# A change to a kernel

A Trainium2 kernel in raw Bass. Each change is traced through the code before it is run; then its result is given, and at the end why.

## The inputs

From the reference program:

~~~python
kernel_name = 'mk_conv_preact_d1_conv_nhwc384_839e98'
_drawn_inputs = setup_inputs
def setup_inputs(seed: int = 0):
    np.random.seed(seed)
    _w = jnp.asarray
    def _rec_inputs():
        import jax
        import jax.numpy as jnp
        _gk = jax.random.key(seed)
        x = -0.000357 + 1 * jax.random.normal(jax.random.fold_in(_gk, 1), (16, 56, 56, 384), jnp.float32)
        return x
    x = _rec_inputs()
    def _L0_conv_setup():
        import jax, jax.numpy as jnp
        import numpy as np
        WS = 7
        HEADS = 12
        HEAD_DIM = 32
        EMBED = 384
        SHIFTED = True
        DISP = WS // 2
        N = WS * WS
        NEG = float('-inf')
        def _shift_masks():
            ul = np.zeros((N, N), np.float32)
            ul[-DISP * WS:, :-DISP * WS] = NEG
            ul[:-DISP * WS, -DISP * WS:] = NEG
            lr = np.zeros((WS, WS, WS, WS), np.float32)
            lr[:, -DISP:, :, :-DISP] = NEG
            lr[:, :-DISP, :, -DISP:] = NEG
            lr = lr.reshape(N, N)
            return (ul, lr)
        def _rel_indices():
            idx = np.array([[x, y] for x in range(WS) for y in range(WS)])
            rel = idx[None, :, :] - idx[:, None, :] + WS - 1
            return rel
        key = jax.random.key(seed)
        k1, k2, k3, k4, k5 = jax.random.split(key, 5)
        B, H, W = (16, 56, 56)
        x = jax.random.normal(k1, (B, H, W, EMBED), jnp.float32)
        w_qkv = jax.random.normal(k2, (3 * HEADS * HEAD_DIM, EMBED), jnp.float32) * 0.02
        pos_emb = jax.random.normal(k3, (2 * WS - 1, 2 * WS - 1), jnp.float32)
        w_out = jax.random.normal(k4, (EMBED, HEADS * HEAD_DIM), jnp.float32) * 0.02
        b_out = jax.random.normal(k5, (EMBED,), jnp.float32) * 0.02
        return {'x': x, 'w_qkv': w_qkv, 'pos_emb': pos_emb, 'w_out': w_out, 'b_out': b_out}
    _L0_conv_all = _L0_conv_setup()
    _L0_conv_in = {k: v for k, v in _L0_conv_all.items() if k in ('w_qkv', 'pos_emb', 'w_out', 'b_out', )}
    del _L0_conv_all
    return {
        "x": x,
        "L0_conv_w_qkv": _L0_conv_in["w_qkv"],
        "L0_conv_pos_emb": _L0_conv_in["pos_emb"],
        "L0_conv_w_out": _L0_conv_in["w_out"],
        "L0_conv_b_out": _L0_conv_in["b_out"],
    }
def setup_inputs(seed=0):
    import zlib
    import numpy as np
    out = dict(_drawn_inputs(seed))
    spreads = {}
    factors = {'L0_conv_b_out': 2.851}
    for name, (base, spread) in spreads.items():
        noise = np.random.default_rng([zlib.crc32(name.encode()), seed]).standard_normal(out[name].shape)
        drawn = base * np.exp(spread * noise) if base else spread * noise
        out[name] = jnp.asarray(drawn.astype(out[name].dtype))
    for name, factor in factors.items():
        out[name] = (out[name] * factor).astype(out[name].dtype)
    return out
~~~

## The kernel

This version passes the check below. Parts that the changes do not touch are left out, as marked.

~~~python
# ... lines 1 to 4 stand in the diff
B, H, W, C = 16, 56, 56, 384
WS, HEADS, HD = 7, 12, 32
DISP = WS // 2
N = WS * WS
NW = W // WS
ROWS = B * (H // WS)
PAIRS = NW // 2
PT = 2 * N
# ... lines 13 to 15 left out
KC = C // 128
GROUPS = 32
GC = C // GROUPS
EPS = 1e-5
TALL = WS - DISP
BIG = 1e30
SP_, SLABS, ST = 112, 4, 7
HALVES = 2 * SLABS
IMG_ROWS = H // WS
LAST = ROWS // 2 - 1
# ... lines 26 to 33 left out
BIAS_ROWS, MASK_ROWS, MAX_ROWS = (0, 64), (49, 50, 51, 125, 126), (52, 113)
# ... lines 35 to 38 left out
def constants():
# ... lines 40 to 43 left out
    for kind in range(2):
# ... lines 45 to 53 left out
    low, right = tok // WS >= TALL, tok % WS >= TALL
# ... lines 55 to 58 left out
    for at in BIAS_ROWS:
# ... lines 60 to 63 left out
    for at in MAX_ROWS:
# ... lines 65 to 70 left out
        for edge in range(2):
# ... lines 72 to 88 left out
    return np.concatenate([t[n] for n, _ in CONSTS], axis=1)
def need(eng, sem, value):
    if isinstance(value, int) and value <= 0:
        return
    eng.wait_ge(sem, value)
FILL = [([("q", 0)], [("k", 0)], [("q", 1)]),
# ... lines 95 to 97 left out
ROW_UNITS = [u for parts in FILL for part in parts for u in part]
STAT_KINDS = ("mean", "var")
FZ_MEAN, FZ_SPREAD, FZ = 6, 8, 21
# ... lines 101 to 125 stand in the diff
    RMAX = bass.bass_isa.ReduceOp.max
    xt = x.rearrange("b h (e s) c -> b (h e) s c", s=SLABS * ST)
    ctx = ExitStack()
    with ctx:
# ... lines 130 to 164 left out
        bc = sb("bc", [128, 4, N], fp32)
        sx = sb("sx", [SP_, 2, ST, C], fp32)
# ... lines 167 to 216 left out
        s_slab = [sem("slab_loaded_first"), sem("slab_loaded_second")]
        s_bn = sem("slab_measured")
        s_fz = sem("statistics_step")
# ... lines 220 to 223 left out
        s_pj = sem("unit_in_psum")
        s_pjr = sem("unit_taken")
# ... lines 226 to 247 left out
        s_out = sem("output_in_psum")
        s_fin = sem("output_made")
        K_LOW, K_HIGH, Q_HIGH, Q_LOW = range(4)
# ... lines 251 to 267 stand in the diff
            dram = dram_[image]
            split = 2 * WS * na
            pieces = []
            if pair < PAIRS - 1:
                c0 = 2 * WS * pair + DISP
                pieces.append((0, split, dram[bass.ds(row_a, na), c0:c0 + 2 * WS, :]))
                pieces.append((split, PT, dram[bass.ds(row_b, nb), c0:c0 + 2 * WS, :]))
            else:
                c0, k = 2 * WS * pair + DISP, 2 * WS - DISP
                pieces.append((0, k * na, dram[bass.ds(row_a, na), c0:W, :].rearrange("r c f -> c r f")))
                pieces.append((k * na, split, dram[bass.ds(row_a, na), 0:DISP, :].rearrange("r c f -> c r f")))
                pieces.append((split, split + k * nb, dram[bass.ds(row_b, nb), c0:W, :].rearrange("r c f -> c r f")))
                pieces.append((split + k * nb, PT, dram[bass.ds(row_b, nb), 0:DISP, :].rearrange("r c f -> c r f")))
            for a, b, d in pieces:
                t = tile_of[a:b]
                if load:
# ... lines 284 to 298 stand in the diff
            sp.dma_start(cst[:, :], const[:, :]).then_inc(s_const, 16)
            sp.dma_start(wnat[:, :, :], w_qkv.rearrange("(a p) c -> p a c", p=128)).then_inc(s_const, 16)
            sp.dma_start(wonat[:, :, :], w_out.rearrange("(a p) c -> p a c", p=128)).then_inc(s_const, 16)
            sp.dma_start(brow[:, :], b_out.rearrange("(a c) -> a c", a=1)).then_inc(s_const, 16)
            def slab(img, s, b):
                sp.dma_start(sx[:, b, :, :], xt[img, :, s * ST:(s + 1) * ST, :]).then_inc(s_slab[b], 16)
            slab(0, 0, 0)
            slab(0, 1, 1)
            sp.wait_ge(s_init, 1)
            row = 2 * WS - 1
            for r in range(WS):
                windows = bass.AP(pos.tensor, r * row, [[1, WS], [row, WS], [1, WS]])
# ... lines 311 to 322 stand in the diff
            sp.wait_ge(s_bn, SLABS - 1)
            slab(1, 0, 0)
            sp.wait_ge(s_bn, SLABS + 1)
            slab(1, 1, 0)
            def reach(sem, value):
                if not (isinstance(value, int) and value <= 0):
                    sp.wait_ge(sem, value)
                    sp.sem_inc(s_reached, 1)
            def stack_row(b, done_units, free):
                reach(s_pjr, done_units)
                reach(s_st, free)
                for part, (kp, qp) in enumerate(((K_HIGH, Q_HIGH), (K_HIGH, Q_LOW), (K_LOW, Q_HIGH))):
                    to = slice(32 * part, 32 * part + 32)
                    for g in range(4):
# ... lines 337 to 372 stand in the diff
        def _(pool):
            nc.gpsimd.memset(bn[:, :], 0.0).then_inc(s_init, 1)
# ... lines 375 to 384 left out
            def x_low(unit, index, slot, b, c, used):
                pool.wait_ge(s_pjr, unit)
                pool.wait_ge(s_xh, index + 1)
# ... lines 388 to 394 stand in the diff
                need(pool, s_store[j], STORES[j % 4] * n)
                nc.gpsimd.tensor_tensor(xb[:, j, :], xs[:, j // 4, j % 4, :], bout[:, :], ALU.add).then_inc(s_xb, 1)
            for c in range(KC):
                x_low(ROW_FIRST - KC + c + 1, c, c % 2, 0, c, 0)
            for c in range(KC):
                x_low(ROW_FIRST + ROW_UNITS.index(("x", c)) + 1, KC + c, (KC + c) % 2, 1, c, 0)
            pool.wait_ge(s_pjr, 14)
            for j in range(3):
                residual(j, 0, j)
            def split_probabilities(t, x_lows):
                pool.wait_ge(s_rb, t + 1)
                pool.wait_ge(s_xb, min(t + 5, 8 * (LAST + 1)) if isinstance(t, int) else t + 5)
                pool.wait_ge(s_xl, x_lows)
                pool.wait_ge(s_ph, t + 1)
# ... lines 409 to 438 stand in the diff
                act.wait_ge(s_pj, unit)
                if kind == "v":
# ... lines 441 to 447 left out
            def x_high(unit, slot, b, c, used):
                act.wait_ge(s_pjr, unit)
                need(act, s_pj, used)
                nc.scalar.activation(xh[:, b, c, :, 0:N], xn[:, slot, :, :], ACT.Copy).then_inc(s_xh, 1)
            act.wait_ge(s_init, 8)
            for c in range(KC):
                x_high(ROW_FIRST - KC + c + 1, c % 2, 0, c, 0)
            u = ROW_FIRST
            for kind, i in ROW_UNITS:
                if kind == "x":
                    x_high(u + 1, (KC + i) % 2, 1, i, 0)
# ... lines 459 to 490 stand in the diff
                nc.scalar.activation(ath[:, :, :], at_out[:, :, 0:PT], ACT.Copy).then_inc(s_ah, 1)
            def shift_rows(t):
# ... lines 493 to 495 left out
            def probabilities(t):
# ... lines 497 to 502 left out
                for w in range(2):
                    rows = slice(w * PAD, (w + 1) * PAD)
                    e = nc.scalar.activation(
                        ph[rows, :, w * PAD:w * PAD + N].rearrange("p (a h) n -> p a h n", a=2),
# ... lines 507 to 516 stand in the diff
            attended_high(end - 2)
            attended_high(end - 1)
        @block.vector
        def _(dve):
# ... lines 521 to 525 left out
            def measure(slab_slot, groups, done, b=0):
                for g in groups:
                    last = nc.vector.bn_stats(st6[:, slab_slot, g, :], sx[:, b, :, g * GC:(g + 1) * GC])
                if done:
                    last.then_inc(s_bn, 1)
            nc.vector.memset(ps_sa[:, :, :], 0.0).then_inc(s_zero, 1)
            dve.wait_ge(s_slab[0], 16)
            measure(0, range(GROUPS), True)
            dve.wait_ge(s_const, 16 * (4 + 2 * WS))
# ... lines 535 to 554 left out
            for w in range(2):
                cols = slice(w * PAD, w * PAD + N)
                for part, at in ((bhi, 0), (blo, 64)):
                    nc.vector.tensor_copy(bt[at:at + N, :, cols],
                                          part[at:at + N, :].unsqueeze(1).broadcast_to([N, 4, N])).then_inc(s_bias, 1)
# ... lines 560 to 566 left out
            for kind in ("w", "o"):
                for c in range(KC):
                    for a in range(3 if kind == "w" else 1):
# ... lines 570 to 572 left out
                        dve.wait_ge(s_pj, u + 1)
                        nc.vector.tensor_scalar(hi_[:, c, cols], ps_pj[u % 2][:, 0:C], s, None, ALU.mult).then_inc(s_cast, 1)
                        dve.wait_ge(s_cast, u + 1)
                        nc.vector.scalar_tensor_tensor(lo_[:, c, cols], ps_pj[u % 2][:, 0:C], s, hi_[:, c, cols],
                                                       ALU.mult, ALU.subtract).then_inc(s_pjr, 1)
                        u += 1
            dve.wait_ge(s_pj, u + 1)
            nc.vector.tensor_tensor(bc[:, :, :], mask_c, ps_pj[u % 2][:, 0:N].unsqueeze(1).broadcast_to([128, 4, N]),
                                    ALU.add).then_inc(s_pjr, 1)
            u += 1
            dve.wait_ge(s_pj, u + 1)
            nc.vector.tensor_copy(bout[:, :], ps_pj[u % 2][0:PT, 0:C]).then_inc(s_pjr, 1)
            u += 1
            def stat_sums():
                nc.vector.tensor_reduce(red1[:, :], st6[:, :, :, 1:5:3].rearrange("p s g e -> p g s e"), AX.XY,
                                        ALU.add).then_inc(s_fz, 1)
                nc.vector.tensor_reduce(red2[:, :], st6[:, :, :, 2:6:3].rearrange("p s g e -> p g s e"), AX.XY,
                                        ALU.add).then_inc(s_fz, 1)
            def stat_mean(unit, bank):
                dve.wait_ge(s_pj, unit)
                nc.vector.tensor_copy(meanb[:, :], ps_pj[bank][:, 0:GROUPS]).then_inc(s_pjr, 1)
            def stat_after_mean(slot, base, i):
                dve.wait_ge(s_fz, base + 2 + i)
# ... lines 596 to 612 left out
                ins.then_inc(s_fz, 1)
            def stat_var(unit, bank):
                dve.wait_ge(s_pj, unit)
                nc.vector.tensor_scalar(varb[:, :], ps_pj[bank][:, 0:GROUPS], EPS, None, ALU.add).then_inc(s_pjr, 1)
                dve.wait_ge(s_pjr, unit)
                nc.vector.tensor_scalar(rs1[:, :].bitcast(i32), varb[:, :].bitcast(i32), 1, None,
                                        ALU.logical_shift_right).then_inc(s_fz, 1)
            def stat_root(slot, base, i):
                v, y = varb[:, :], rs0[:, :]
                dve.wait_ge(s_fz, base + FZ_SPREAD + 1 + i)
# ... lines 623 to 636 left out
                ins.then_inc(s_fz, 1)
            for s in range(1, SLABS):
                dve.wait_ge(s_slab[s % 2], 16 * (s // 2 + 1))
# ... lines 640 to 643 left out
            dve.wait_ge(s_pjr, u + 1)
# ... lines 645 to 650 left out
            dve.wait_ge(s_slab[0], 16 * 3)
            measure(0, range(GROUPS), True)
            dve.wait_ge(s_fz, FZ)
            def x_norm(unit, bank, index, slot, img, c):
                dve.wait_ge(s_pj, unit)
                need(dve, s_xh, index - 1)
                need(dve, s_xl, index - 1)
                nc.vector.tensor_scalar(xn[:, slot, :, :].rearrange("p w n -> p (w n)"), ps_pj[bank][:, 0:RT],
                                        coef[:, img, c:c + 1], coef[:, img, KC + c:KC + c + 1],
                                        ALU.subtract, ALU.mult).then_inc(s_pjr, 1)
            def low(bank, hi, kind, i, b, p_free, stack_sem, stack_need):
                dve.wait_ge(s_hi, hi)
                if kind == "v":
                    need(dve, s_pv, p_free)
                    nc.vector.tensor_tensor(vl[:, b, i, :, :], ps_pj[bank][:, 0:C].rearrange("p (h d) -> p h d", h=HEADS),
                                            vh[:, b, i, :, 0:HD], ALU.subtract).then_inc(s_pjr, 1)
                else:
                    need(dve, stack_sem, stack_need)
                    hp, lp = (K_HIGH, K_LOW) if kind == "k" else (Q_HIGH, Q_LOW)
                    nc.vector.tensor_tensor(qk[:, lp, i, :], ps_pj[bank][:, 0:RT], qk[:, hp, i, :],
                                            ALU.subtract).then_inc(s_pjr, 1)
            for c in range(KC):
                x_norm(u + 1, u % 2, c, c % 2, 0, c)
                u += 1
            h = 0
            for kind, i in ROW_UNITS:
                if kind == "x":
                    x_norm(u + 1, u % 2, KC + i, (KC + i) % 2, 0, i)
                else:
                    low(u % 2, h + 1, kind, i, 0, 0, None, 0)
# ... lines 681 to 704 stand in the diff
            def attended_low(t):
                dve.wait_ge(s_ah, t + 1)
# ... lines 707 to 717 left out
            def max_columns(part):
                at = MAX_ROWS[part]
# ... lines 720 to 740 left out
            def split_probabilities(t):
                dve.wait_ge(s_ph, t + 1)
# ... lines 743 to 768 stand in the diff
                    between(5)
# ... lines 770 to 800 stand in the diff
            normalize(end - 2)
            output(end - 3, 5)
            split_probabilities(end - 1)
            attended_low(end - 2)
            invert(end - 1)
            normalize(end - 1)
            output(end - 2, 6)
            attended_low(end - 1)
            output(end - 1, 7)
        @block.tensor
        def _(pe):
            mm = nc.tensor.matmul
            def bank_free(unit):
                need(pe, s_pjr, unit - 2)
            pe.wait_ge(s_const, 16 * (4 + 2 * WS))
            u = 0
            for kind in ("w", "o"):
                for c in range(KC):
                    for a in range(3 if kind == "w" else 1):
# ... lines 820 to 823 left out
                        m.then_inc(s_pj, 1)
# ... lines 825 to 827 left out
            mm(ps_pj[u % 2][:, 0:N], const_of("flip", N), bs[0:N, :], start=True, stop=True).then_inc(s_pj, 1)
            u += 1
            bank_free(u + 1)
            mm(ps_pj[u % 2][0:PT, 0:C], const_of("ones", 1)[:, 0:PT], brow[:, :], start=True, stop=True).then_inc(s_pj, 1)
            u += 1
            def stat_unit(kind, unit, bank, fz):
                bank_free(unit)
                pe.wait_ge(s_fz, fz)
                mm(ps_pj[bank][:, 0:GROUPS], const_of("mean_of", SP_), (red1 if kind == "mean" else red4)[:, :],
                   start=True, stop=True).then_inc(s_pj, 1)
# ... lines 838 to 840 left out
            def x_unit(unit, bank, b, c, loaded):
                bank_free(unit)
                pe.wait_ge(s_load[b], loaded)
                for p in range(PAIRS):
                    m = nc.tensor.transpose(ps_pj[bank][:, p * PT:(p + 1) * PT], xs[:, b, p, c * 128:(c + 1) * 128],
                                            perm_in[:, 1 if p == PAIRS - 1 else 0, :])
                m.then_inc(s_pj, 1)
            def project_unit(unit, bank, kind, i, b, x_ready):
# ... lines 849 to 861 left out
                m.then_inc(s_pj, 1)
            for c in range(KC):
                x_unit(u + 1, u % 2, 0, c, LOADS)
                u += 1
            for kind, i in ROW_UNITS:
                if kind == "x":
                    x_unit(u + 1, u % 2, 1, i, LOADS)
# ... lines 869 to 882 stand in the diff
                for hi in range(HH):
                    c, g = divmod(hh * HH + hi, 4)
                    for w in range(2):
                        cols = slice((2 * p + w) * N, (2 * p + w + 1) * N)
                        k_, q_ = stack[0:96, b, g, 0, c, cols], stack[0:96, b, g, 1, c, cols]
# ... lines 888 to 895 stand in the diff
                need(pe, s_tc, t)
                for hh in range(2):
                    m = score_blocks(ps_sa, odd, p, hh, False, start=True, stop=True)
                m.then_inc(s_sa, 1)
            def shift_rows(t):
                pe.wait_ge(s_ml, t + 1)
                need(pe, s_tc, t)
# ... lines 903 to 924 stand in the diff
                    mm(out, ph[:, h, :], v, start=True, stop=False, skip_group_check=True)
                    mm(out[:, 0:HD], ph[:, h, :], vl[:, odd, p, h, :], start=False, stop=False, skip_group_check=True)
                    m = mm(out, pl[:, h, :], v, start=False, stop=True, skip_group_check=True)
                m.then_inc(s_pv, 1)
            def transpose_attended(t, k):
                pe.wait_ge(s_av, t + 1)
                need(pe, s_fin, t)
                for c in range(KC):
                    m = nc.tensor.transpose(at_out[:, c, :],
                                            av[:, 4 * c:4 * c + 4, :].rearrange("p h d -> p (h d)"),
                                            perm_out[:, 1 if k % 4 == PAIRS - 1 else 0, :])
                m.then_inc(s_at, 1)
            def project_out(t):
                pe.wait_ge(s_al, t + 1)
                for c in range(KC):
                    for n_, (a, w) in enumerate(((ath, woh), (ath, wol), (atl, woh))):
# ... lines 941 to 981 stand in the diff
def kernel(x, L0_conv_w_qkv, L0_conv_pos_emb, L0_conv_w_out, L0_conv_b_out):
    import concourse.bacc as bacc
    from concourse.bass_utils import run_bass_kernel_spmd
# ... lines 985 to 989 left out
    out = nc.dram_tensor("out", (B, H, W, C), mybir.dt.float32, kind="ExternalOutput").ap()
# ... lines 991 to 993 left out
~~~

## The check

Each version is built for the chip and then run in the instruction-level simulator with its race detector on. The run must end, and the outputs must be finite and agree with the reference within bounds. A version can fail by a data race, a semaphore race, a deadlock, NaN or inf, wrong values, a read of memory that it has not written, or a refusal by the build. The simulator fills memory that was never written with NaN and refuses most reads of bytes that still belong to an earlier tile.

## Change 1, to the kernel above

~~~diff
--- before.py
+++ after.py
@@ -1,4 +1,5 @@
 from contextlib import ExitStack
+from dataclasses import dataclass
 import numpy as np
 import concourse.bass as bass
 from concourse import mybir
@@ -101,25 +102,57 @@
 MEAN_STEPS, ROOT_STEPS = FZ_SPREAD - 2, FZ - FZ_SPREAD - 1
 BS_MADE, SC_MADE = 13, 17
 BN_AT = [13, 9, 5, 5, 0, 0, 0, 0]
-def step_units(k):
-    first, second, third = FILL[k % 4]
-    return first, second, [("mean", 0)] * (k == 4) + [("var", 0)] * (k == 5) + third
-def all_units(ks):
-    return [u for k in ks for part in step_units(k) for u in part]
-UNITS = len(all_units(range(8)))
+PARTS = IMG_ROWS // 2
+STAT_PART = PARTS - 2
+@dataclass(frozen=True)
+class Tick:
+    image: object
+    part: int
+    @property
+    def n(self):
+        return self.image * PARTS + self.part
+    @property
+    def known(self):
+        return isinstance(self.image, int)
+    @property
+    def first(self):
+        return self.known and self.n == 0
+    @property
+    def last(self):
+        return self.known and self.n == LAST
+    @property
+    def measures(self):
+        return not (self.known and self.image == B - 1)
+    @property
+    def finishes(self):
+        return self.part == STAT_PART and self.measures
+    @property
+    def back(self):
+        return Tick(self.image, self.part - 1) if self.part else Tick(self.image - 1, PARTS - 1)
+    @property
+    def ahead_image(self):
+        return self.image + (self.part + 1) // PARTS
+def step_units(tk, k):
+    first, second, third = ([u for u in part if u[0] != "x" or not tk.last] for part in FILL[k % 4])
+    return first, second, [("mean", 0)] * (k == 4 and tk.finishes) + [("var", 0)] * (k == 5 and tk.finishes) + third
+def units_in(tk, ks=range(8)):
+    return [u for k in ks for part in step_units(tk, k) for u in part]
 PRO_UNITS = 12 + 2 + 2 + 3 + 13
-def unit_at(k, kind, i):
-    return len(all_units(range(k))) + all_units([k]).index((kind, i))
-def x_before(k):
-    return [(k - 1, u, c) for u, c in all_units([k - 1]) if u == "x"] if k else []
-assert not any(u == "x" for u, _ in all_units([7]))
-X_TICK = [next(k for k in range(4) if ("x", c) in all_units([k])) for c in range(KC)]
+IMAGE_UNITS = sum(len(units_in(Tick(0, part))) for part in range(PARTS))
+def units_before(tk):
+    return PRO_UNITS + tk.image * IMAGE_UNITS + sum(len(units_in(Tick(tk.image, part))) for part in range(tk.part))
+def unit_at(tk, k, kind, i):
+    return len(units_in(tk, range(k))) + units_in(tk, [k]).index((kind, i))
+def x_before(tk, k):
+    return [(k - 1, u, c) for u, c in units_in(tk, [k - 1]) if u == "x"] if k else []
+assert not any(u == "x" for u, _ in units_in(Tick(0, 0), [7]))
+X_TICK = [next(k for k in range(4) if ("x", c) in units_in(Tick(0, 0), [k])) for c in range(KC)]
 ROW_FIRST = PRO_UNITS - 13
-def v_unit(n, odd, p):
-    if isinstance(n, int) and n == 0 and odd == 0:
+def v_unit(tk, odd, p):
+    if tk.first and odd == 0:
         return ROW_FIRST + ROW_UNITS.index(("v", p))
-    k = (0 if odd else 4) + (2 if p < 2 else 3)
-    return PRO_UNITS + UNITS * (n if odd else n - 1) + unit_at(k, "v", p)
+    k, by = (0 if odd else 4) + (2 if p < 2 else 3), tk if odd else tk.back
+    return units_before(by) + unit_at(by, k, "v", p)
 def build(nc, x, w_qkv, pos, w_out, b_out, const, y):
     fp32, f16, bf16, i32 = mybir.dt.float32, mybir.dt.float16, mybir.dt.bfloat16, mybir.dt.int32
     ALU, ACT, AX = mybir.AluOpType, mybir.ActivationFunctionType, mybir.AxisListType
@@ -251,17 +284,17 @@
         STACK = 12 * 16
         LOADS = (2 * 3 + 4) * 16
         STORES = [32, 32, 32, 64]
-        def unit_count(n, k, kind, i):
-            return PRO_UNITS + UNITS * n + unit_at(k, kind, i) + 1
-        def hi_index(n, k, kind, i):
-            before = 10 + 20 * n + 10 * (k // 4)
+        def unit_count(tk, k, kind, i):
+            return units_before(tk) + unit_at(tk, k, kind, i) + 1
+        def hi_index(tk, k, kind, i):
+            before = 10 + 20 * tk.n + 10 * (k // 4)
             return before + [u for u in ROW_UNITS if u[0] != "x"].index((kind, i))
-        def x_units(n, k, c):
-            return 6 + 6 * n + 3 * (k // 4) + c
-        def x_free(n, odd):
-            if isinstance(n, int) and n == 0 and not odd:
+        def x_units(tk, k, c):
+            return 6 + 6 * tk.n + 3 * (k // 4) + c
+        def x_free(tk, odd):
+            if tk.first and not odd:
                 return ROW_FIRST + ROW_UNITS.index(("v", PAIRS - 1)) + 1
-            return unit_count(n if odd else n - 1, 3 if odd else 7, "v", PAIRS - 1)
+            return unit_count(tk if odd else tk.back, 3 if odd else 7, "v", PAIRS - 1)
         def move_row(eng, dram_, tile_of, sems, pair, load, at):
             na, nb = TALL, DISP
             image, row_a, row_b = at
@@ -284,15 +317,15 @@
                     eng.dma_start(t, d).then_inc(sems, 16)
                 else:
                     eng.dma_start(d, t).then_inc(sems, 16)
-        def rows_of(n, odd):
-            first = 2 * WS * (n & 3) + WS * odd
-            after = 2 * WS * ((n + 1) & 3) if odd else first + WS
-            return (n >> 2) & (B - 1), first + DISP, after
-        def bias_kind(n, odd, pair):
+        def rows_of(tk, odd):
+            first = 2 * WS * tk.part + WS * odd
+            after = 2 * WS * ((tk.part + 1) % PARTS) if odd else first + WS
+            return tk.image, first + DISP, after
+        def ahead(tk):
+            return Tick(tk.ahead_image, (tk.part + 1) % PARTS)
+        def bias_kind(tk, odd, pair):
             edge = 1 if pair == PAIRS - 1 else 0
-            if not odd:
-                return edge
-            return (((n & 3) + 1) >> 2) * 2 + edge
+            return (2 if odd and tk.part == PARTS - 1 else 0) + edge
         block = ctx.enter_context(nc.Block())
         @block.sync
         def _(sp):
@@ -311,12 +344,12 @@
                 for at in (0, 64):
                     q = at + r * WS
                     sp.dma_start(bn[q:q + WS, :].rearrange("p (r c) -> p r c", r=WS), windows).then_inc(s_const, 16)
-            def load_row(n, odd):
-                at = rows_of(n, odd)
+            def load_row(tk, odd):
+                at = rows_of(tk, odd)
                 for p in range(PAIRS):
                     move_row(sp, x, xs[:, odd, p, :], s_load[odd], p, True, at)
-            load_row(0, 0)
-            load_row(0, 1)
+            load_row(Tick(0, 0), 0)
+            load_row(Tick(0, 0), 1)
             for s in range(2, SLABS):
                 sp.wait_ge(s_bn, s - 1)
                 slab(0, s, s % 2)
@@ -337,36 +370,39 @@
                         sp.dma_start(stack[to, b, g, :, :, :],
                                      qk[32 * g:32 * g + 32, kp:qp + 1:qp - kp, :, :]).then_inc(s_stack[b], 16)
             stack_row(0, ROW_FIRST + ROW_UNITS.index(("k", KC - 1)) + 1, 0)
-            def step(n, first=False, last=False):
+            def step(tk):
+                n = tk.n
                 for k in range(8):
                     odd, p, t = k // 4, k % 4, 8 * n + k
-                    if p == 0 and not last:
+                    if p == 0 and not tk.last:
                         reach(s_xb, 8 * n + 4 * odd + 4)
-                        reach(s_pj, ROW_FIRST + 13 if first and odd else
-                             (ROW_FIRST if first else unit_count(n - 1, 4 * odd + X_TICK[2], "x", 2)))
-                        load_row(n + 1, odd)
-                    if p == 2 and not (last and odd):
-                        stack_row(1 - odd, unit_count(n, 4 * odd + 1, "k", 2), 8 * n + 4 * odd)
-                    if k == 5 and not last:
-                        m = n + 2
+                        reach(s_pj, ROW_FIRST + 13 if tk.first and odd else
+                             (ROW_FIRST if tk.first else unit_count(tk.back, 4 * odd + X_TICK[2], "x", 2)))
+                        load_row(ahead(tk), odd)
+                    if p == 2 and not (tk.last and odd):
+                        stack_row(1 - odd, unit_count(tk, 4 * odd + 1, "k", 2), 8 * n + 4 * odd)
+                    if k == 5 and tk.measures:
                         reach(s_bn, SLABS + 2 + n)
-                        slab_at = (m & 3) * ST
-                        img = ((m >> 2) + 1) & (B - 1)
-                        sp.dma_start(sx[:, 0, :, :], xt[img, :, bass.ds(slab_at, ST), :]).then_inc(s_slab[0], 16)
-                    if not (first and k < 3):
-                        store(t - 3, n, k - 3)
-            def store(t, n, j):
+                        slab_at = ((tk.part + 2) % PARTS) * ST
+                        img = (tk.image + (tk.part + 2) // PARTS + 1) & (B - 1)
+                        sp.dma_start(sx[:, 0, :, :], xt[img, :, slab_at:slab_at + ST, :]).then_inc(s_slab[0], 16)
+                    if not (tk.first and k < 3):
+                        store(t - 3, tk, k - 3)
+            def store(t, tk, j):
                 reach(s_fin, t + 1)
                 if j < 0:
-                    n, j = n - 1, j + 8
-                at = rows_of(n, j // 4)
+                    tk, j = tk.back, j + 8
+                at = rows_of(tk, j // 4)
                 move_row(sp, y, xb[:, j, :], s_store[j], j % 4, False, at)
-            step(0, first=True)
-            with nc.sync.Fori(1, LAST) as n:
-                step(n)
-            step(LAST, last=True)
+            def image(m):
+                for part in range(PARTS):
+                    step(Tick(m, part))
+            image(0)
+            with nc.sync.Fori(1, B - 1) as m:
+                image(m)
+            image(B - 1)
             for j in range(5, 8):
-                store(8 * LAST + j, LAST, j)
+                store(8 * LAST + j, Tick(B - 1, PARTS - 1), j)
             for j in range(8):
                 sp.wait_ge(s_store[j], STORES[j % 4] * (LAST + 1))
         @block.gpsimd
@@ -388,7 +424,7 @@
                 need(pool, s_pj, used)
                 nc.gpsimd.tensor_tensor(xl[:, b, c, :, 0:N], xn[:, slot, :, :], xh[:, b, c, :, 0:N],
                                         ALU.subtract).then_inc(s_xl, 1)
-            def residual(t, n, j, first=False):
+            def residual(t, n, j):
                 if j >= 8:
                     n, j = n + 1, j - 8
                 pool.wait_ge(s_load[j // 4], LOADS * (n + 1))
@@ -409,30 +445,34 @@
                 need(pool, s_pv, t)
                 nc.gpsimd.tensor_tensor(pl[PAD:, :, PAD:PAD + N], pf[PAD:, :, :], ph[PAD:, :, PAD:PAD + N],
                                         ALU.subtract).then_inc(s_pl[1], 1)
-            def x_lows(n, k):
-                for at, kind, c in x_before(k):
+            def x_lows(tk, k):
+                for at, kind, c in x_before(tk, k):
                     odd = at // 4
-                    x_low(unit_count(n, at, kind, c), x_units(n, at, c), (odd + c) % 2, odd, c, x_free(n, odd))
-            def step(n, first=False, last=False):
+                    x_low(unit_count(tk, at, kind, c), x_units(tk, at, c), (odd + c) % 2, odd, c, x_free(tk, odd))
+            def step(tk):
+                n = tk.n
                 for k in range(8):
                     t = 8 * n + k
-                    if not (last and k >= 4):
-                        x_lows(n, k)
-                    if not (last and k + 3 >= 8):
-                        residual(t + 3, n, k + 3, first)
-                    if not (first and k < 1):
-                        split_probabilities(t - 1, n * 6 + 6 + sum(len(x_before(i)) for i in range(min(k + 1, 4) if last else k + 1)))
+                    if not (tk.last and k >= 4):
+                        x_lows(tk, k)
+                    if not (tk.last and k + 3 >= 8):
+                        residual(t + 3, n, k + 3)
+                    if not (tk.first and k < 1):
+                        split_probabilities(t - 1, n * 6 + 6 + sum(len(x_before(tk, i)) for i in range(min(k + 1, 4) if tk.last else k + 1)))
                         pool.wait_ge(s_pl[1], t)
                     pool.wait_ge(s_tc, t + 1)
                     nc.gpsimd.tensor_tensor(
                         rb[:, :, :, :], tq[:, :, :].unsqueeze(2).broadcast_to([128, 2, HH, N]),
                         const_of("own_head").unsqueeze(1).unsqueeze(3).broadcast_to([128, 2, HH, N]),
                         ALU.mult).then_inc(s_rb, 1)
-            step(0, first=True)
-            with nc.gpsimd.Fori(1, LAST) as n:
-                step(n)
-            step(LAST, last=True)
-            split_probabilities(8 * (LAST + 1) - 1, 6 * LAST + 9)
+            def image(m):
+                for part in range(PARTS):
+                    step(Tick(m, part))
+            image(0)
+            with nc.gpsimd.Fori(1, B - 1) as m:
+                image(m)
+            image(B - 1)
+            split_probabilities(8 * (LAST + 1) - 1, 6 * LAST + 6)
         @block.scalar
         def _(act):
             def high(unit, kind, i, b, p_free, stack_sem, stack_need, bank):
@@ -459,32 +499,32 @@
                 else:
                     high(u + 1, kind, i, 0, 0, None, 0, u % 2)
                 u += 1
-            def units(n, k, part):
-                base = PRO_UNITS + UNITS * n
+            def units(tk, k, part):
+                base, n = units_before(tk), tk.n
                 odd = k // 4
-                for kind, i in step_units(k)[part]:
-                    j = unit_at(k, kind, i)
+                for kind, i in step_units(tk, k)[part]:
+                    j = unit_at(tk, k, kind, i)
                     if kind not in STAT_KINDS and kind != "x":
                         high(base + j + 1, kind, i, 1 - odd, 8 * n + 4 * odd - 4 + i + 1,
                              s_stack[odd], STACK * (n + 1), j % 2)
-            def x_highs(n, k):
-                for at, kind, c in x_before(k):
+            def x_highs(tk, k):
+                for at, kind, c in x_before(tk, k):
                     odd = at // 4
-                    x_high(unit_count(n, at, kind, c), (odd + c) % 2, odd, c, x_free(n, odd))
-            def step(n, first=False, last=False):
+                    x_high(unit_count(tk, at, kind, c), (odd + c) % 2, odd, c, x_free(tk, odd))
+            def step(tk):
                 for k in range(8):
-                    t = 8 * n + k
-                    if not (first and k < 3):
+                    t = 8 * tk.n + k
+                    if not (tk.first and k < 3):
                         attended_high(t - 3)
-                    if not (last and k >= 4):
-                        units(n, k, 0)
-                        x_highs(n, k)
-                        units(n, k, 1)
-                    if not (first and k < 1):
+                    if not (tk.last and k >= 4):
+                        units(tk, k, 0)
+                        x_highs(tk, k)
+                        units(tk, k, 1)
+                    if not (tk.first and k < 1):
                         probabilities(t - 1)
                     shift_rows(t)
-                    if not (last and k >= 4):
-                        units(n, k, 2)
+                    if not (tk.last and k >= 4):
+                        units(tk, k, 2)
             def attended_high(t):
                 act.wait_ge(s_at, t + 1)
                 need(act, s_out, t)
@@ -507,10 +547,13 @@
                         ps_st[rows, :, 0:HH * N].rearrange("p a (h n) -> p a h n", h=HH), ACT.Exp, scale=sc[rows, 0:1])
                 e.then_inc(s_ph, 1)
             act.wait_ge(s_pre, SC_MADE)
-            step(0, first=True)
-            with nc.scalar.Fori(1, LAST) as n:
-                step(n)
-            step(LAST, last=True)
+            def image(m):
+                for part in range(PARTS):
+                    step(Tick(m, part))
+            image(0)
+            with nc.scalar.Fori(1, B - 1) as m:
+                image(m)
+            image(B - 1)
             end = 8 * (LAST + 1)
             attended_high(end - 3)
             probabilities(end - 1)
@@ -681,24 +724,24 @@
                     h += 1
                 u += 1
             assert u == PRO_UNITS
-            def units(n, k, part, first):
-                base, odd = PRO_UNITS + UNITS * n, k // 4
-                for kind, i in step_units(k)[part]:
-                    j = unit_at(k, kind, i)
+            def units(tk, k, part):
+                base, odd, n = units_before(tk), k // 4, tk.n
+                for kind, i in step_units(tk, k)[part]:
+                    j = unit_at(tk, k, kind, i)
                     if kind == "x":
                         if i == 0:
-                            dve.wait_ge(s_fz, FZ * (n + 1))
-                        x_norm(base + j + 1, j % 2, x_units(n, k, i), (odd + i) % 2, (n + 1) >> 2, i)
+                            dve.wait_ge(s_fz, FZ * (tk.ahead_image + 1))
+                        x_norm(base + j + 1, j % 2, x_units(tk, k, i), (odd + i) % 2, tk.ahead_image, i)
                     elif kind == "mean":
                         stat_mean(base + j + 1, j % 2)
                     elif kind == "var":
                         stat_var(base + j + 1, j % 2)
                     else:
-                        low(j % 2, hi_index(n, k, kind, i) + 1, kind, i, 1 - odd,
+                        low(j % 2, hi_index(tk, k, kind, i) + 1, kind, i, 1 - odd,
                             8 * n + 4 * odd - 4 + i + 1, s_stack[odd], STACK * (n + 1))
-            def logits(t, n, k):
+            def logits(t, tk, k):
                 dve.wait_ge(s_sa, t + 1)
-                bias = bc[:, bias_kind(n, k // 4, k % 4), :]
+                bias = bc[:, bias_kind(tk, k // 4, k % 4), :]
                 nc.vector.tensor_tensor(lg[:, :, :, :], ps_sa[:, :, 0:HH * N].rearrange("p a (h n) -> p a h n", h=HH),
                                         bias.unsqueeze(1).unsqueeze(1).broadcast_to([128, 2, HH, N]),
                                         ALU.add).then_inc(s_lg, 1)
@@ -743,26 +786,26 @@
                 need(dve, s_pv, t)
                 nc.vector.tensor_tensor(pl[0:PAD, :, 0:N], pf[0:PAD, :, :], ph[0:PAD, :, 0:N],
                                         ALU.subtract).then_inc(s_pl[0], 1)
-            def step(n, first=False, last=False):
-                measured = 0
+            def step(tk):
+                measured, n = 0, tk.n
                 steps = iter([(stat_after_mean, i) for i in range(MEAN_STEPS)] + [(stat_root, i) for i in range(ROOT_STEPS)])
                 def between(since=4):
-                    if last or k < since:
+                    if not tk.finishes or k < since:
                         return
                     f, i = next(steps, (None, 0))
                     if f:
                         if f is stat_after_mean and i == 0:
-                            dve.wait_ge(s_pjr, unit_count(n, 4, "mean", 0))
-                        f(((n + 1) >> 2) + 1, FZ * (n + 1), i)
+                            dve.wait_ge(s_pjr, unit_count(tk, 4, "mean", 0))
+                        f(tk.image + 1, FZ * (tk.image + 1), i)
                 for k in range(8):
                     t = 8 * n + k
-                    logits(t, n, k)
+                    logits(t, tk, k)
                     maxima(t, k)
-                    if not (last and k >= 4):
-                        units(n, k, 0, first)
-                    if not (first and k < 3):
+                    if not (tk.last and k >= 4):
+                        units(tk, k, 0)
+                    if not (tk.first and k < 3):
                         attended_low(t - 3)
-                    if not last and k == 4:
+                    if tk.finishes and k == 4:
                         dve.wait_ge(s_bn, SLABS + 2 + n)
                         stat_sums()
                     maxima_by_window(t, k)
@@ -770,31 +813,34 @@
                     maxima_high(t)
                     between(5)
                     maxima_low(t)
-                    if not (first and k < 2):
+                    if not (tk.first and k < 2):
                         invert(t - 2)
-                    if not (first and k < 2):
+                    if not (tk.first and k < 2):
                         normalize(t - 2)
-                    if not (last and k >= 4):
-                        units(n, k, 1, first)
-                    if not last and k == 0:
+                    if not (tk.last and k >= 4):
+                        units(tk, k, 1)
+                    if tk.measures and k == 0:
                         dve.wait_ge(s_slab[0], 16 * (4 + n))
-                    if not last and BN_AT[k]:
-                        measure((n + 1) & 3, range(measured, measured + BN_AT[k]), measured + BN_AT[k] == GROUPS)
+                    if tk.measures and BN_AT[k]:
+                        measure((tk.part + 1) % PARTS, range(measured, measured + BN_AT[k]), measured + BN_AT[k] == GROUPS)
                         measured += BN_AT[k]
                     between(5)
-                    if not (first and k < 3):
+                    if not (tk.first and k < 3):
                         output(t - 3, k - 3)
                     between(5)
-                    if not (first and k < 1):
+                    if not (tk.first and k < 1):
                         split_probabilities(t - 1)
-                    if not (last and k >= 4):
-                        units(n, k, 2, first)
+                    if not (tk.last and k >= 4):
+                        units(tk, k, 2)
                     between()
                     between()
-            step(0, first=True)
-            with nc.vector.Fori(1, LAST) as n:
-                step(n)
-            step(LAST, last=True)
+            def image(m):
+                for part in range(PARTS):
+                    step(Tick(m, part))
+            image(0)
+            with nc.vector.Fori(1, B - 1) as m:
+                image(m)
+            image(B - 1)
             end = 8 * (LAST + 1)
             attended_low(end - 3)
             invert(end - 2)
@@ -869,14 +915,14 @@
                 else:
                     project_unit(u + 1, u % 2, kind, i, 0, KC)
                 u += 1
-            def units(n, k, part, last):
-                base, odd = PRO_UNITS + UNITS * n, k // 4
-                for kind, i in step_units(k)[part]:
-                    j = unit_at(k, kind, i)
+            def units(tk, k, part):
+                base, odd, n = units_before(tk), k // 4, tk.n
+                for kind, i in step_units(tk, k)[part]:
+                    j = unit_at(tk, k, kind, i)
                     if kind == "x":
-                        x_unit(base + j + 1, j % 2, odd, i, LOADS * (n + (1 if last else 2)))
+                        x_unit(base + j + 1, j % 2, odd, i, LOADS * (n + 2))
                     elif kind in STAT_KINDS:
-                        stat_unit(kind, base + j + 1, j % 2, FZ * (n + 1) + (2 if kind == "mean" else FZ_MEAN))
+                        stat_unit(kind, base + j + 1, j % 2, FZ * (tk.image + 1) + (2 if kind == "mean" else FZ_MEAN))
                     else:
                         project_unit(base + j + 1, j % 2, kind, i, 1 - odd, 6 * n + 6 + 3 * odd)
             def score_blocks(out, b, p, hh, transposed, **flags):
@@ -888,8 +934,8 @@
                         a, r = (k_, q_) if transposed else (q_, k_)
                         m = mm(out[w * PAD:w * PAD + N, hh, hi * N:(hi + 1) * N], a, r, **flags)
                 return m
-            def scores(t, n, k):
-                odd, p = k // 4, k % 4
+            def scores(t, tk, k):
+                odd, p, n = k // 4, k % 4, tk.n
                 if p == 0:
                     pe.wait_ge(s_stack[odd], STACK * (n + 1))
                 need(pe, s_lg, t)
@@ -903,22 +949,22 @@
                 for hh in range(2):
                     m = mm(rows_out[:, hh, :], mt[:, hh, :], eb[:, :], start=True, stop=True)
                 m.then_inc(s_tp, 1)
-            def transposed_scores(t, n, k):
+            def transposed_scores(t, tk, k):
                 odd, p = k // 4, k % 4
                 pe.wait_ge(s_rb, t + 1)
                 need(pe, s_ph, t)
-                kind = bias_kind(n, odd, p)
+                kind = bias_kind(tk, odd, p)
                 for hh in range(2):
                     out = ps_st[:, hh, 0:HH * N]
                     mm(out, bt[:, kind, :], rb[:, hh, :, :].rearrange("p h n -> p (h n)"),
                        start=True, stop=False, skip_group_check=True)
                     m = score_blocks(ps_st, odd, p, hh, True, start=False, stop=True, skip_group_check=True)
                 m.then_inc(s_st, 1)
-            def attend(t, n, k):
+            def attend(t, tk, k):
                 odd, p = k // 4, k % 4
                 for w in range(2):
                     pe.wait_ge(s_pl[w], t + 1)
-                pe.wait_ge(s_pjr, v_unit(n, odd, p) + 1)
+                pe.wait_ge(s_pjr, v_unit(tk, odd, p) + 1)
                 need(pe, s_av, t)
                 for h in range(HEADS):
                     out, v = pv_out[:, h, :], vh[:, odd, p, h, :]
@@ -941,41 +987,44 @@
                         m = mm(ps_post[0:PT, 0:C], a[:, c, :], w[:, c, :], start=c == 0 and n_ == 0,
                                stop=c == KC - 1 and n_ == 2)
                 m.then_inc(s_out, 1)
-            def back(n, k, lag):
-                return (n, k - lag) if k >= lag else (n - 1, k - lag + 8)
-            def step(n, first=False, last=False):
+            def back(tk, k, lag):
+                return (tk, k - lag) if k >= lag else (tk.back, k - lag + 8)
+            def step(tk):
                 for k in range(8):
-                    t = 8 * n + k
-                    scores(t, n, k)
-                    if not (first and k < 3):
+                    t = 8 * tk.n + k
+                    scores(t, tk, k)
+                    if not (tk.first and k < 3):
                         transpose_attended(t - 3, k - 3 + 8)
-                    if not (last and k >= 4):
-                        units(n, k, 0, last)
-                    if not (first and k < 2):
-                        attend(t - 2, *back(n, k, 2))
-                    if not (last and k >= 4):
-                        units(n, k, 1, last)
-                    if not (first and k < 1):
-                        transposed_scores(t - 1, *back(n, k, 1))
-                    if not (first and k < 3):
+                    if not (tk.last and k >= 4):
+                        units(tk, k, 0)
+                    if not (tk.first and k < 2):
+                        attend(t - 2, *back(tk, k, 2))
+                    if not (tk.last and k >= 4):
+                        units(tk, k, 1)
+                    if not (tk.first and k < 1):
+                        transposed_scores(t - 1, *back(tk, k, 1))
+                    if not (tk.first and k < 3):
                         project_out(t - 3)
                     shift_rows(t)
-                    if not (last and k >= 4):
-                        units(n, k, 2, last)
+                    if not (tk.last and k >= 4):
+                        units(tk, k, 2)
+            def image(m):
+                for part in range(PARTS):
+                    step(Tick(m, part))
             pe.wait_ge(s_init, 8)
             pe.wait_ge(s_zero, 1)
             pe.wait_ge(s_bias, 7)
-            step(0, first=True)
-            with nc.tensor.Fori(1, LAST) as n:
-                step(n)
-            step(LAST, last=True)
+            image(0)
+            with nc.tensor.Fori(1, B - 1) as m:
+                image(m)
+            image(B - 1)
             end = 8 * (LAST + 1)
             transpose_attended(end - 3, 5)
-            attend(end - 2, LAST, 6)
-            transposed_scores(end - 1, LAST, 7)
+            attend(end - 2, Tick(B - 1, PARTS - 1), 6)
+            transposed_scores(end - 1, Tick(B - 1, PARTS - 1), 7)
             project_out(end - 3)
             transpose_attended(end - 2, 6)
-            attend(end - 1, LAST, 7)
+            attend(end - 1, Tick(B - 1, PARTS - 1), 7)
             project_out(end - 2)
             transpose_attended(end - 1, 7)
             project_out(end - 1)
~~~

### Trace

1. The hunks, in order.
   - Header: adds `dataclass`.
   - Constants: `Tick(image, part)`; per-tick unit lists that put mean/var only at part 2 and drop "x" on the last tick; `IMAGE_UNITS`, `units_before`, `v_unit`.
   - Counts: `unit_count`, `hi_index`, `x_units`, `x_free`, `rows_of`, `ahead`, `bias_kind` take a Tick.
   - Sync: loads, `sx` slabs and stores, with a loop over images.
   - Pool: `x_lows`, and a final count of `6 * LAST + 6`.
   - Scalar: units and x_high.
   - Vector: statistics only when `tk.finishes`, with `s_fz` targets per image.
   - Tensor: units, `x_unit` load target, `back`.

2. Sizes. ROWS = 16·8 = 128, LAST = 63, PARTS = 4, STAT_PART = 2. `Fori(1, B - 1)` follows the old `Fori(1, LAST)` plus `step(LAST)` shape, so m runs 1..14 and images 0 and 15 are unrolled. Ticks 0..3, 4..59 and 60..63 make 64.

3. Unit numbering. `ROW_UNITS` holds 13 units (PRO_UNITS ends in 13; h counts 10 of them, x is 3), so a plain tick has 26 units and a part-2 tick 28.
   - IMAGE_UNITS = 26+26+28+26 = 106. Images 0..14 all satisfy `measures`, so `units_before(Tick(15,0))` = 32+15·106 is right.
   - Image 15, part 2 does not finish and has 26; `units_before(Tick(15,3))` sums with image 15 ticks, so it adds 78.
   - The last tick has 10 units in k<4.

4. Does the bank still alternate? Each user takes `j % 2` with j local to the tick. Bases 32, 106·m, 26, 52 and 80 are all even, so the local parity equals the global parity. `bank_free` waits `s_pjr` ≥ unit−2, which is exactly the previous user of that bank. All three engines call the same `step_units(tk, k)`, so `s_pj` and `s_pjr` advance together.

5. Crossing an image: `tk.back` for Tick(m,0) is Tick(m−1,3). `v_unit` for odd=0 gives units_before(m−1,3) plus the k=6/7 slot, the unit that wrote `vh[:, 0, p]`. For Tick(0,0), `tk.first` takes the prologue branch in `v_unit`, `x_free` and the load reach, so Tick(−1,3) supplies no unit number. `back(tk, k, 2)` at k=0 yields (tk.back, 6), and `bias_kind` reads part 3 there, giving 2+edge as the old `((n & 3)+1 >> 2)*2` did.

6. Slab flow. The prologue leaves `s_bn` at 5 after slab 0 of image 1, and `s_slab[0]` at 64 after four loads into buffer 0.
   - Tick 0 waits 16·4 and measures slot 1 over k=0..3 (13+9+5+5=32), so `s_bn` = 6. Sync at k=5 waits SLABS+2+0 = 6 and loads slab 2 of image 1.
   - Tick 1 measures slot 2, tick 2 slot 3, `s_bn` = 8.
   - Tick 2 at k=4 waits SLABS+2+2 = 8, then sums slots 0..3, all of image 1.
   - Tick 2 loads image 2 slab 0; tick 3 measures it into slot 0 only after `stat_sums`, whose `s_fz` increments later DVE steps waited for. No overwrite precedes the sum.
   - The tail: ticks 58 and 59 load slabs of image 16&15 = 0, legal addresses. Image 15 stops both load and measure together, and the final load into `sx` has no reader.

7. Statistics count. Prologue `s_fz` = 21. Tick 2 adds 2 (sums), 6 mean steps, 1 from `stat_var`, 12 root steps: 21, total 42.
   - PE mean waits 21·1+2 = 23; var waits 21+6 = 27. DVE bases are FZ·(image+1) = 21.
   - Are there enough `between` calls? At k=4 only the two `between()` fire: mean steps 0,1. At k=5 four `between(5)` precede `units(tk,5,2)`: steps 2..5, then `stat_var`. Then two root steps, and six at k=6, leave four for k=7, which offers six. All 18 steps are issued inside tick 2.
   - Does PE var block on a step DVE only issues after something PE must still do? It needs step 3, at k=5's second `between(5)`. DVE's work at k=5 before that point is `logits`, maxima, `units(tk, 5, 0)`, `attended_low(t - 3)` and the consumers of maxima; PE issues `shift_rows(t)` before `units(tk, k, 2)`. That order is unchanged, and no circular wait shows in the printed lines.

8. Consumption of the coefficients. The x units in parts 0..2 use `ahead_image` = image and wait FZ·(image+1). Part 3 uses image+1 and waits FZ·(image+2): for image 0, 42, met at the end of tick 2. The slot written is `tk.image + 1`, equal to the old ((n+1)>>2)+1 at n=4i+2. The largest is 15. The page warning that the DRAIN after every DVE op does not make a dependent read safe is met by `dve.wait_ge(s_fz, ...)` ahead of `x_norm`.

9. Do the dropped x units on tick 63 leave a wait starved? Tick 63, k<4 projects the odd row: `project_unit(..., 1 - odd, 6*n+6)` with n=63 wants 384. x totals: 6 + 6·63 = 384. Pool's last-tick sum of `x_before` is zero, so `split_probabilities` waits 384, and the end call 6·63+6 = 384. The old +9 counted the three dropped units. `hi_index` counts only non-x units, so its 10+20·63 base stands.

10. Loads and stores. x units in tick n wait LOADS·(n+2), the row issued at that tick; only tick 63 loads nothing, and it has no x unit. Reuse of `xs` is held by `reach(s_xb, ...)` and the back tick's x unit 2, present since back is never tick 63. `rows_of` part 3, odd: rows 52..55 and 0..2, in bounds. Stores with j<0 address `tk.back`. Final `s_store` targets are unchanged.

11. Legality. `isinstance(value, int)` guards still see ints for images 0 and 15. `[...] * (k == 4 and tk.finishes)` is a bool product. `residual` lost an unused argument; every call passes three. `tk.image == B - 1` is never evaluated on a register because `known` short-circuits.
   - Old `& (B - 1)` on the DRAM row index is gone; m+1 ≤ 15 and m−1 ≥ 0 hold at run time. How the builder bounds such an expression is not visible.
   - Fewer `reach` calls occur in image 15; no printed line waits on `s_reached`, and any waiter stands in omitted lines.

12. Weighing. No count disagrees across engines. The riskiest new access is the part-3 read of `coef[:, image + 1]` after statistics made only once per image; `dve.wait_ge(s_fz, FZ * (tk.ahead_image + 1))` closes it. What is left is builder risk, from a loop body four times longer and the unmasked index. The forecast is that it passes.

Verdict before the run: it passes the check (chance of passing: 84 in 100).

### Result

The version passed the check. It also gave the right result on a Trainium2 chip.

## Why change 1 passed

A near version deadlocked:

~~~text
DeadlockException: Deadlock detected!
simulate(): machine quiescent with 5 timeline(s) still parked — deadlock:
  Core 0: PE waits for DVE, DVE waits for ACT, ACT waits for PE.
  The program has branches, so an instruction said to be still to come may never run.
  Core 0: PE is stuck at I-24207 (EventSemaphore, just before kernel.py:906): unit_taken (Sem125) is 1700 and must be >= 1701. DVE I-10438 (TensorTensor, kernel.py:713) would add 1, but comes 1 instruction after I-10437, where DVE is stuck; 12 more instructions would add to it.
[cut]
~~~

From that version to this one:

~~~diff
--- before.py
+++ after.py
@@ -134,5 +134,5 @@
         return self.image + (self.part + 1) // PARTS
 def step_units(tk, k):
-    first, second, third = FILL[k % 4]
+    first, second, third = ([u for u in part if u[0] != "x" or not tk.last] for part in FILL[k % 4])
     return first, second, [("mean", 0)] * (k == 4 and tk.finishes) + [("var", 0)] * (k == 5 and tk.finishes) + third
 def units_in(tk, ks=range(8)):
@@ -141,5 +141,5 @@
 IMAGE_UNITS = sum(len(units_in(Tick(0, part))) for part in range(PARTS))
 def units_before(tk):
-    return PRO_UNITS + tk.image * IMAGE_UNITS + sum(len(units_in(Tick(0, part))) for part in range(tk.part))
+    return PRO_UNITS + tk.image * IMAGE_UNITS + sum(len(units_in(Tick(tk.image, part))) for part in range(tk.part))
 def unit_at(tk, k, kind, i):
     return len(units_in(tk, range(k))) + units_in(tk, [k]).index((kind, i))
@@ -473,5 +473,5 @@
                 image(m)
             image(B - 1)
-            split_probabilities(8 * (LAST + 1) - 1, 6 * LAST + 9)
+            split_probabilities(8 * (LAST + 1) - 1, 6 * LAST + 6)
         @block.scalar
         def _(act):
@@ -921,5 +921,5 @@
                     j = unit_at(tk, k, kind, i)
                     if kind == "x":
-                        x_unit(base + j + 1, j % 2, odd, i, LOADS * (n + (1 if tk.last else 2)))
+                        x_unit(base + j + 1, j % 2, odd, i, LOADS * (n + 2))
                     elif kind in STAT_KINDS:
                         stat_unit(kind, base + j + 1, j % 2, FZ * (tk.image + 1) + (2 if kind == "mean" else FZ_MEAN))
~~~

The most fragile place is the unit count at image 15, because that image measures nothing. Its part 2 therefore has no mean or var unit: 26 units, where images 0 to 14 have 28. `sum(len(units_in(Tick(tk.image, part))) ...)` keeps the count right: 26+26+26 = 78, so tick 63 starts from 32 + 15·106 + 78 = 1700.

The near version summed `Tick(0, part)`, giving 26+26+28 = 80 and a base of 1702. Its first unit there is numbered 1703. `need(pe, s_pjr, unit - 2)` then asks for 1701, while only 1700 units had been issued and taken. The message shows exactly this: `unit_taken` "is 1700 and must be >= 1701".

The rest of the cycle is likely as follows, the waits not being named: DVE in `low` waits on `s_hi`, ACT in `high` waits on `s_pj`, and PE never issues the unit. That `project_unit` calls `bank_free` stands in omitted lines.

The deciding rule comes from the code: a wait's target must count the units really issued before it. The other differing hunks drop tick 63's x units and adjust the counts to match; the message does not point to them.

The trace in hindsight. Step 3 decided it: "`units_before(Tick(15,3))` sums with image 15 ticks, so it adds 78", which recounts to base 1700, the number in the message. Steps 4 and 9 recount too: all bases are even, and 6 + 6·63 = 384 matches `6 * LAST + 6`.

One slip, in step 11: "Old `& (B - 1)` on the DRAM row index is gone". In `rows_of` that mask was on the image index, and `& (B - 1)` still stands in the slab's `img`. Step 5 also joins two calls: `back(tk, k, 2)` feeds `attend`, which does not use `bias_kind`; `bias_kind` is reached from `transposed_scores` through `back(tk, k, 1)`, which at k=0 gives `(tk.back, 7)`. The value 2+edge still holds at an image crossing.

The pass settles step 11's doubt about how the builder bounds the unmasked image, and step 7's "no circular wait shows in the printed lines", which rested partly on left-out DVE and ACT lines. Step 12 names the `coef` read as riskiest; the near run broke at the count of step 3 instead.

To carry over. When some loop iterations issue fewer units than others, recompute every cumulative semaphore target for the short iterations themselves, above all for the part that follows the dropped units in the last image.
